# A change to a kernel

A Trainium2 kernel in raw Bass. Each change is traced through the code before it is run; then its result is given, and at the end why.

## The inputs

From the reference program:

~~~python
kernel_name = 'mk_decoder_preln_d2_seqx_r4_1bd807'
~~~

The reference program's inputs, by name, type and shape:

~~~text
x: float32 [8, 256, 256]
ctx_1024: float32 [8, 77, 256]
mask_1x1xSxS2_fk1: float32 [1, 1, 256, 77]
L0_attn_w_qkv: float32 [768, 256]
L0_attn_b_qkv: float32 [768]
L0_attn_qn_w: float32 [16]
L0_attn_kn_w: float32 [16]
L0_attn_w_proj: float32 [256, 256]
L0_attn_b_proj: float32 [256]
L0_xattn_Wq: float32 [256, 256]
L0_xattn_Wk: float32 [256, 256]
L0_xattn_Wv: float32 [256, 256]
L0_xattn_gq: float32 [16]
L0_xattn_bq: float32 [16]
L0_xattn_gk: float32 [16]
L0_xattn_bk: float32 [16]
L0_xattn_Wo: float32 [256, 256]
L0_xattn_bo: float32 [256]
L0_ffn_centroids: float32 [16, 256]
L0_ffn_expert_biases: float32 [16]
L0_ffn_Wr: float32 [16, 256, 256]
L0_ffn_br: float32 [16, 256]
L0_ffn_Ws: float32 [2, 256, 256]
L0_ffn_bs: float32 [2, 256]
L1_attn_Wq: float32 [256, 256]
L1_attn_bq: float32 [256]
L1_attn_Wk: float32 [256, 256]
L1_attn_bk: float32 [256]
L1_attn_Wv: float32 [256, 256]
L1_attn_bv: float32 [256]
L1_attn_Wo: float32 [256, 256]
L1_attn_bo: float32 [256]
L1_attn_head_mask: float32 [16]
L1_xattn_wq_w: float32 [256, 256]
L1_xattn_wq_b: float32 [256]
L1_xattn_wk_w: float32 [256, 256]
L1_xattn_wk_b: float32 [256]
L1_xattn_wv_w: float32 [256, 256]
L1_xattn_wv_b: float32 [256]
L1_xattn_dense_w: float32 [256, 256]
L1_xattn_dense_b: float32 [256]
L1_ffn_sim_matrix: float32 [256, 8]
L1_ffn_gates: float32 [8]
L1_ffn_q_proj: float32 [8, 256, 128]
L1_ffn_k_proj: float32 [8, 256, 128]
L1_ffn_v_proj: float32 [8, 256, 128]
L1_ffn_o_proj: float32 [8, 128, 256]
~~~

## The kernel

This version passes the check below. Parts that the changes do not touch are left out, as marked.

~~~python
import numpy as np
from contextlib import ExitStack, contextmanager
import concourse.bass as bass
from concourse import mybir
fp32 = mybir.dt.float32
bf16 = mybir.dt.bfloat16
ALU = mybir.AluOpType
ACT = mybir.ActivationFunctionType
AX = mybir.AxisListType
B, S, C = 8, 256, 256
SK = 77
H, DH = 16, 16
P = 128
T = B * S // P
PARTS = 6
LN_EPS = 1e-5
RMS_EPS = 1e-6
SCALE = DH ** -0.5
N_ROUTED = 16
N_ATTN = 8
TILES_OF = (slice(0, 1), slice(1, 3))
# ... lines 22 to 27 stand in the diff
        self.sem = sem
        self.per_batch = per_batch
        self.opening = opening
    def after(self, b, n):
        value = b * self.per_batch + n + self.opening
        assert isinstance(value, int) or value.min_val > 0
        return value
def wait_apart(engine):
    engine.nop(nofuse=True)
# ... lines 37 to 44 left out
def at(i, n=1):
    if isinstance(i, int):
        return slice(i, i + n)
    return bass.ds(i, n)
def self_attention(nc, shared, name, wqkv, bqkv, wo, qk_gain, at_end=None):
    x = shared.x
    with ExitStack() as ctx:
# ... lines 52 to 71 left out
        parts = [sb(f"parts_{n}", [P, 2 * H, PARTS, DH], bf16) for n in "qk"]
        stacks = [[sb(f"stack_{n}{u}", [P, H, S], bf16) for n in "qk"] for u in range(2)]
# ... lines 74 to 93 left out
        rstd_done = signal("rstd_done", 1)
# ... lines 95 to 99 left out
        qk_done = signal("qk_done", 2)
        v_done = signal("v_done", 1)
# ... lines 102 to 111 left out
        stack_in_psum = signal("stack_in_psum", 8)
        k_stack_done = signal("k_stack_done", 4)
        q_stack_done = signal("q_stack_done", 4)
# ... lines 115 to 119 left out
        max_t_done = signal("max_t_done", 1)
# ... lines 121 to 124 left out
        den_done = signal("den_done", 2)
        log_done = signal("log_done", 2)
        recip_done = signal("recip_done", 2)
        attn_done = signal("attn_done", 2)
        out_in_psum = signal("out_in_psum", 1)
        x_done = signal("x_done", 1, opening=1)
        ones_done = signal("ones_done", 4)
# ... lines 132 to 142 stand in the diff
                nc.gpsimd.tensor_scalar(var_eps[:, :], mean_var[:, :, 1], LN_EPS, None, ALU.add).then_inc(var_done.sem, 1)
                pool.wait_ge(var_done.sem, var_done.after(b, 1))
                nc.gpsimd.tensor_tensor(rstd[:, :], var_eps[:, :], shared.neg_half[:, 0:2], ALU.pow).then_inc(rstd_done.sem, 1)
            def split(b):
                for n in range(2):
                    pool.wait_ge(high_done.sem, high_done.after(b, n + 1))
                    high = parts[n][:, :, (0, 2)[n], :]
                    nc.gpsimd.tensor_tensor(rest[:, n], qk[:, n], high, ALU.subtract).then_inc(rest_done.sem, 1)
                for n in range(2):
                    pool.wait_ge(middle_done.sem, middle_done.after(b, n + 1))
# ... lines 153 to 162 stand in the diff
            split(B - 1)
            if at_end:
                at_end(pool)
        @block.sync
        def _(sp):
            def max_row(b, u):
                sp.wait_ge(max_t_done.sem, max_t_done.after(b, 1))
                for part in range(2):
                    row = PARTS * DH + part
                    sp.dma_start(stacks[u][0][row:row + 1], neg_max_t[part * H:(part + 1) * H, :]).then_inc(max_row_done.sem, 16)
# ... lines 173 to 175 left out
            sp.wait_ge(max_row_done.sem, max_row_done.after(B - 1, 32))
        @block.tensor
        def _(pe):
            def project(b):
                pe.wait_ge(xn_done.sem, xn_done.after(b, 2))
                for t in range(2):
                    for c in range(2):
# ... lines 183 to 188 stand in the diff
                                                wqkv[:, c, 0:2 * C], start=(c == 0), stop=(c == 1))
                    last.then_inc(qk_in_psum.sem, 1)
            def values(b):
                for t in range(2):
                    for c in range(2):
                        last = nc.tensor.matmul(v_bank[:, t, :], xn_t[:, c, t * P:(t + 1) * P],
                                                wqkv[:, c, 2 * C:3 * C], start=(c == 0), stop=(c == 1))
                last.then_inc(v_in_psum.sem, 1)
            def stack(b, u):
                for n in range(8):
# ... lines 199 to 202 left out
                    for h in range(4):
                        for t in range(2):
                            src = parts[which][:, t * H + 4 * (n % 4) + h].rearrange("p a d -> p (a d)")
                            last = nc.tensor.transpose(stack_bank(n)[0:PARTS * DH, h, t * P:(t + 1) * P], src, shared.ident_bf[:, :])
                    last.then_inc(stack_in_psum.sem, 1)
            def maxima(b, u, h):
                q, k = stacks[u]
                if h == 0:
                    pe.wait_ge(q_stack_done.sem, q_stack_done.after(b, 4))
                    pe.wait_ge(k_stack_done.sem, k_stack_done.after(b, 4))
                    pe.wait_ge(max_t_done.sem, max_t_done.after(b, 0))
                if h == 1:
                    pe.wait_ge(v_done.sem, v_done.after(b, 1))
                if h >= 2:
                    pe.wait_ge(max_done.sem, max_done.after(b, h - 1))
                for t in range(2):
                    last = nc.tensor.matmul(max_bank[h % 2][:, t, :], q[0:PARTS * DH, h, t * P:(t + 1) * P],
                                            k[0:PARTS * DH, h, :], start=True, stop=True)
                last.then_inc(max_in_psum.sem, 1)
            def max_transposed(b):
                pe.wait_ge(max_parts_done.sem, max_parts_done.after(b, 1))
                for t in range(2):
                    last = nc.tensor.transpose(neg_max_bank[0:2 * H, t * P:(t + 1) * P],
                                               neg_max_parts[:, t].rearrange("p a h -> p (a h)"), shared.ident_bf[:, :])
                last.then_inc(max_t_in_psum.sem, 1)
            def scores(b, u, p, left):
                q, k = stacks[u]
                if p == 0:
                    pe.wait_ge(max_row_done.sem, max_row_done.after(b, 32))
                    pe.wait_ge(q_stack_done.sem, q_stack_done.after(b, 4 * (1 + min(left, 1))))
                    pe.wait_ge(probs_done.sem, probs_done.after(b, 0))
                if p == 1:
                    pe.wait_ge(qk_done.sem, qk_done.after(b, 2 * (1 + min(left, 2))))
                if p >= 2:
                    pe.wait_ge(probs_done.sem, probs_done.after(b, p - 1))
                rows = PARTS * DH + 2
# ... lines 239 to 243 left out
            def weigh(b, u, g):
                if g % 2 == 0 and g == 0:
                    pe.wait_ge(v_done.sem, v_done.after(b, 1))
# ... lines 247 to 251 left out
                                                probs[:, (h // 2) % 4, h % 2, kt, :], start=(kt == 0), stop=(kt == 1))
                last.then_inc(attn_in_psum.sem, 1)
            def output(b):
                pe.wait_ge(attn_done.sem, attn_done.after(b, 2))
                for t in range(2):
                    for g in range(4):
# ... lines 258 to 276 stand in the diff
                    pe.wait_ge(probs_done.sem, probs_done.after(b, H // 2))
                    values(b + 2)
# ... lines 279 to 308 stand in the diff
                act.wait_ge(xn_t_in_psum.sem, xn_t_in_psum.after(b, 1))
                nc.scalar.activation(xn_t[:, :, :], xn_bank[:, :, :], ACT.Copy).then_inc(xn_t_done.sem, 1)
            def square(b):
                act.wait_ge(qk_done.sem, qk_done.after(b, 2))
                nc.scalar.activation(qk_sq[:, :], qk[:, :], ACT.Square).then_inc(sq_done.sem, 1)
            def head_rms(b):
                act.wait_ge(ms_done.sem, ms_done.after(b, 1))
                nc.scalar.activation(head_ln[:, :], head_ms[:, :], ACT.Ln, bias=shared.rms_eps[:, :], scale=1.0 / DH).then_inc(ln_ms_done.sem, 1)
                act.wait_ge(ln_ms_done.sem, ln_ms_done.after(b, 1))
                nc.scalar.activation(head_rs[:, :], head_ln[:, :], ACT.Exp, scale=-0.5).then_inc(head_rs_done.sem, 1)
            def high(b):
                if qk_gain is not None:
                    act.wait_ge(qk_scaled.sem, qk_scaled.after(b, 1))
                    act.wait_ge(q_gained.sem, q_gained.after(b, 1))
                else:
                    act.wait_ge(qk_done.sem, qk_done.after(b, 2))
# ... lines 325 to 328 left out
            def stack_k(b, u):
                for n in range(4):
                    act.wait_ge(stack_in_psum.sem, stack_in_psum.after(b, n + 1))
                    nc.scalar.activation(stacks[u][1][0:PARTS * DH, 4 * n:4 * n + 4, :], stack_bank(n)[0:PARTS * DH], ACT.Copy)\
                        .then_inc(k_stack_done.sem, 1)
            def max_transposed(b):
                act.wait_ge(max_t_in_psum.sem, max_t_in_psum.after(b, 1))
                nc.scalar.activation(neg_max_t[:, :], neg_max_bank[0:2 * H, :], ACT.Copy).then_inc(max_t_done.sem, 1)
            def reciprocal(b, pair):
                act.wait_ge(den_done.sem, den_done.after(b, pair + 1))
# ... lines 339 to 351 stand in the diff
                for p in range(H // 2):
                    act.wait_ge(scores_in_psum.sem, scores_in_psum.after(b, p + 1))
                    if p >= 4:
                        act.wait_ge(attn_in_psum.sem, attn_in_psum.after(b, p // 2 - 1))
                    nc.scalar.activation(probs[:, p % 4], prob_bank[p % 2][:, :], ACT.Exp, scale=SCALE).then_inc(probs_done.sem, 1)
                    if left >= 2 and p == 1 and qk_gain is not None:
                        head_rms(b + 2)
                    if left >= 2 and p == 3:
                        high(b + 2)
                    if p == 6:
                        reciprocal(b, 0)
                reciprocal(b, 1)
                if left >= 2:
                    stack_k(b + 2, u)
                if left >= 1:
# ... lines 367 to 376 stand in the diff
            for b in range(B - 4, B):
                batch(b, b % 2, min(3, B - 1 - b))
        @block.vector
        def _(dve):
            def moments(b):
                for t in range(2):
                    nc.vector.bn_stats(stats[:, t], x[:, at(2 * b + t), :]).then_inc(stats_done.sem, 1)
                for t in range(2):
                    dve.wait_ge(stats_done.sem, stats_done.after(b, t + 1))
                    wait_apart(dve)
                    nc.vector.bn_aggr(mean_var[:, t], stats[:, t]).then_inc(moments_done.sem, 1)
            def normalise(b):
                dve.wait_ge(rstd_done.sem, rstd_done.after(b, 1))
                dve.wait_ge(moments_done.sem, moments_done.after(b, 2))
                dve.wait_ge(xn_t_in_psum.sem, xn_t_in_psum.after(b, 0))
                for t in range(2):
                    nc.vector.tensor_scalar(xn[:, t], x[:, at(2 * b + t), :], mean_var[:, t, 0:1], rstd[:, t:t + 1],
                                            ALU.subtract, ALU.mult).then_inc(xn_done.sem, 1)
            def projected(b):
                for t in range(2):
                    dve.wait_ge(qk_in_psum.sem, qk_in_psum.after(b, t + 1))
                    nc.vector.tensor_tensor(qk[:, :, t * H:(t + 1) * H, :],
                                            prob_bank[1][:, t].rearrange("p a (h d) -> p a h d", d=DH),
                                            bqkv[:, 0:2 * C].rearrange("p (a h d) -> p a h d", a=2, d=DH), ALU.add).then_inc(qk_done.sem, 1)
            def values(b, u):
                dve.wait_ge(v_in_psum.sem, v_in_psum.after(b, 1))
                bias = bqkv[:, 2 * C:3 * C].rearrange("p (h d) -> p h d", d=DH).unsqueeze(1).broadcast_to([P, 2, H, DH])
                nc.vector.tensor_tensor(v[u][:, :, :, 0:DH], v_bank[:, :, :].rearrange("p t (h d) -> p t h d", d=DH), bias, ALU.add)\
                    .then_inc(v_done.sem, 1)
            def head_ms_sum(b):
                dve.wait_ge(sq_done.sem, sq_done.after(b, 1))
                nc.vector.tensor_reduce(head_ms[:, :], qk_sq[:, :].rearrange("p a h d -> p (a h) d"), AX.X, ALU.add).then_inc(ms_done.sem, 1)
            def head_rms(b):
# ... lines 410 to 414 left out
                nc.vector.tensor_tensor(qk[:, 0], qk[:, 0], qk_gain[:, :].unsqueeze(1).broadcast_to([P, 2 * H, DH]), ALU.mult)\
                    .then_inc(q_gained.sem, 1)
            def middle(b):
                for n in range(2):
                    dve.wait_ge(rest_done.sem, rest_done.after(b, n + 1))
                    first, step = ((3, 2), (0, 5))[n]
                    nc.vector.tensor_copy(parts[n][:, :, first:6:step, :], rest[:, n].unsqueeze(2).broadcast_to([P, 2 * H, 2, DH]))\
                        .then_inc(middle_done.sem, 1)
            def stack_q(b, u):
                for n in range(4):
                    dve.wait_ge(stack_in_psum.sem, stack_in_psum.after(b, n + 5))
                    nc.vector.tensor_copy(stacks[u][0][0:PARTS * DH, 4 * n:4 * n + 4, :], stack_bank(4 + n)[0:PARTS * DH])\
                        .then_inc(q_stack_done.sem, 1)
# ... lines 428 to 438 left out
                wait_apart(dve)
                nc.vector.stream_shuffle(den[:, pair], work_bank[pair][:, :, :], [DH] * 32).then_inc(den_done.sem, 1)
            def divide(b, pair):
                dve.wait_ge(recip_done.sem, recip_done.after(b, pair + 1))
                nc.vector.tensor_tensor(attn[:, pair], work_bank[pair][:, :, :], den[:, pair], ALU.mult).then_inc(attn_done.sem, 1)
            def residual(b):
# ... lines 445 to 464 stand in the diff
                    if left >= 2 and qk_gain is not None:
                        if p == 0:
# ... lines 467 to 472 stand in the diff
                        middle(b + 2)
                    if p == 5:
# ... lines 475 to 480 stand in the diff
                if left >= 2:
                    values(b + 2, u)
# ... lines 483 to 504 stand in the diff
    with ExitStack() as ctx:
        def sb(n, shape, dt=fp32):
            return ctx.enter_context(nc.sbuf_tensor(f"{name}_{n}", shape, dt))
        def ps(n, shape, dt=fp32):
            return ctx.enter_context(nc.psum_tensor(f"{name}_{n}", shape, dt))
        signals = []
# ... lines 511 to 527 left out
        parts = [sb("parts_q", [P, 2 * H, PARTS, DH], bf16), sb("parts_k", [P, H, PARTS, DH], bf16)]
        q_stack = sb("q_stack", [PARTS * DH, H, S], bf16)
        k_stack = sb("k_stack", [PARTS * DH, H, SK], bf16)
# ... lines 531 to 548 left out
        rstd_done = signal("rstd_done", 1)
# ... lines 550 to 555 left out
        qk_done = signal("qk_done", 2)
        v_done = signal("v_done", 1)
# ... lines 558 to 589 left out
        qk_ready = qk_done if masked else normed
# ... lines 591 to 605 left out
        def _(pool):
# ... lines 607 to 611 left out
            def normalise(b):
                pool.wait_ge(moments_done.sem, moments_done.after(b, 2))
                wait_apart(pool)
                nc.gpsimd.tensor_scalar(var_eps[:, :], mean_var[:, :, 1], LN_EPS, None, ALU.add).then_inc(var_done.sem, 1)
                pool.wait_ge(var_done.sem, var_done.after(b, 1))
                nc.gpsimd.tensor_tensor(rstd[:, :], var_eps[:, :], shared.neg_half[:, 0:2], ALU.pow).then_inc(rstd_done.sem, 1)
# ... lines 618 to 634 left out
            def batch(b, u, left=4):
                if masked:
                    shift(b)
                if left >= 4:
                    normalise(b + 4)
                if left >= 2:
                    split(b + 2, u)
            normalise(0)
            normalise(1)
            split(0, 0)
            normalise(2)
            split(1, 1)
            normalise(3)
            with pool.Fori(0, (B - 4) // 2) as pair:
                for u in range(2):
                    batch(pair * 2 + u, u)
            for b in range(B - 4, B):
                batch(b, b % 2, B - 1 - b)
# ... lines 653 to 655 left out
        def _(pe):
            def keys(b, u, values_before):
                pe.wait_ge(loaded[u].sem, 8 * (b - u) + 16)
                pe.wait_ge(v_done.sem, v_done.after(values_before, 0))
                pe.wait_ge(qk_done.sem, qk_done.after(b, 0))
# ... lines 661 to 663 left out
            def values(b, u, keys_before):
                pe.wait_ge(qk_done.sem, qk_done.after(keys_before, 2))
                for c in range(2):
                    last = nc.tensor.matmul(kv_bank[0:SK, C:2 * C], ctx_t[u][:, c, :], wkv[:, c, C:2 * C], start=(c == 0), stop=(c == 1))
                last.then_inc(v_in_psum.sem, 1)
            def transpose_xn(b):
                pe.wait_ge(xn_done.sem, xn_done.after(b, 2))
                pe.wait_ge(qk_done.sem, qk_done.after(b, 0))
# ... lines 672 to 681 left out
            def stack(b):
                pe.wait_ge(low_done.sem, low_done.after(b, 2))
                out = ring[0][:, :, :].bitcast(bf16)
                for h in range(H):
                    last = nc.tensor.transpose(out[0:PARTS * DH, h // 8, SK_PAD * (h % 8):SK_PAD * (h % 8) + SK],
                                               parts[1][0:SK, h].rearrange("p a d -> p (a d)"), shared.ident_bf[0:SK, 0:SK])
                last.then_inc(k_stack_in_psum.sem, 1)
                for half in range(2):
# ... lines 690 to 692 left out
                    for h in range(8):
                        for t in range(2):
                            last = nc.tensor.transpose(out[0:PARTS * DH, h // 4, S * (h % 4) + t * P:S * (h % 4) + (t + 1) * P],
# ... lines 696 to 732 left out
            def weigh(b, u, g):
                if g == 0:
                    pe.wait_ge(x_done.sem, x_done.after(b, 0))
                    pe.wait_ge(v_done.sem, v_done.after(b, 1))
# ... lines 737 to 741 left out
            def output(b):
                pe.wait_ge(attn_done.sem, attn_done.after(b, 2))
                for t in range(2):
                    for g in range(4):
                        last = nc.tensor.matmul(work_bank[0][:, t, :], attn[:, g // 2, g % 2, t * P:(t + 1) * P], wo[:, g, :],
                                                start=(g == 0), stop=(g == 3))
                last.then_inc(out_in_psum.sem, 1)
            def batch(b, u, left=4):
# ... lines 750 to 773 left out
                if left >= 1:
                    pe.wait_ge(probs_done.sem, probs_done.after(b, 4))
                    stack(b + 1)
                if left >= 2:
                    values(b + 2, u, b + 2 + min(left - 2, 1))
                output(b)
# ... lines 780 to 782 left out
            for b in range(3):
# ... lines 784 to 786 left out
                if b < 2:
                    values(b, b, b)
                if b == 1:
                    stack(0)
            with pe.Fori(0, (B - 4) // 2) as pair:
                for u in range(2):
                    batch(pair * 2 + u, u)
            for b in range(B - 4, B):
                batch(b, b % 2, B - 1 - b)
        @block.scalar
        def _(act):
            def xn_transposed(b):
                act.wait_ge(xn_t_in_psum.sem, xn_t_in_psum.after(b, 1))
                nc.scalar.activation(xn_t[:, :, :], q_bank[:, :, :], ACT.Copy).then_inc(xn_t_done.sem, 1)
            def projected(b, u):
                act.wait_ge(q_in_psum.sem, q_in_psum.after(b, 1))
                if not (isinstance(b, int) and b < 2):
                    act.wait_ge(rest_done.sem, rest_done.after(b - 1, 0))
                nc.scalar.activation(qk[u][:, 0:2 * H, :], q_bank[:, :, :].rearrange("p t (h d) -> p (t h) d", d=DH), ACT.Copy)\
                    .then_inc(qk_done.sem, 1)
                act.wait_ge(k_in_psum.sem, k_in_psum.after(b, 1))
                nc.scalar.activation(qk[u][0:SK, 2 * H:3 * H, :], kv_bank[0:SK, 0:C].rearrange("p (h d) -> p h d", d=DH), ACT.Copy)\
                    .then_inc(qk_done.sem, 1)
            def square(b, u):
                act.wait_ge(centred.sem, centred.after(b, 1))
                nc.scalar.activation(qk_sq[:, :, :], qk[u][:, :, :], ACT.Square).then_inc(sq_done.sem, 1)
# ... lines 813 to 820 left out
            def high(b, u):
                act.wait_ge(qk_ready.sem, qk_ready.after(b, n_qk_ready))
                for n in range(2):
                    first = (0, 2)[n]
                    heads = (2 * H, H)[n]
                    nc.scalar.activation(parts[n][:, :, first:first + 3, :], qk[u][:, HEADS_OF[n]].unsqueeze(2).broadcast_to([P, heads, 3, DH]),
                                         ACT.Copy).then_inc(high_done.sem, 1)
            def stack_k(b):
                act.wait_ge(k_stack_in_psum.sem, k_stack_in_psum.after(b, 1))
                src = ring[0][:, :, :].bitcast(bf16)[0:PARTS * DH].rearrange("p a (h s) -> p (a h) s", s=SK_PAD)
                nc.scalar.activation(k_stack[:, :, :], src[:, :, 0:SK], ACT.Copy).then_inc(k_stack_done.sem, 1)
            def stack_q(b):
                act.wait_ge(q_stack_in_psum.sem, q_stack_in_psum.after(b, 2))
                nc.scalar.activation(q_stack[:, 8:16, :], ring[0][:, :, :].bitcast(bf16)[0:PARTS * DH].rearrange("p a (h s) -> p (a h) s", s=S),
                                     ACT.Copy).then_inc(q_high_stack_done.sem, 1)
# ... lines 836 to 858 left out
            def batch(b, u, left=4):
                if masked:
                    if left >= 3:
                        xn_transposed(b + 3)
# ... lines 863 to 868 left out
                else:
# ... lines 870 to 872 left out
                    if left >= 3:
                        xn_transposed(b + 3)
                    sigmoids(b, (2, 3))
                    if left >= 3:
                        projected(b + 3, 1 - u)
                    copy_attn(b)
                    if left >= 3:
                        square(b + 3, 1 - u)
                if left >= 1:
                    stack_k(b + 1)
                    stack_q(b + 1)
                if left >= 2:
                    high(b + 2, u)
            act.wait_ge(zeros_done.sem, 4)
            for b in range(2):
                xn_transposed(b)
                if not masked:
                    projected(b, b)
                    square(b, b)
                    head_rs_of(b)
                if b == 0:
                    high(0, 0)
            stack_k(0)
            stack_q(0)
            high(1, 1)
            xn_transposed(2)
            if not masked:
                projected(2, 0)
                square(2, 0)
            with act.Fori(0, (B - 4) // 2) as pair:
                for u in range(2):
                    batch(pair * 2 + u, u)
            for b in range(B - 4, B):
                batch(b, b % 2, B - 1 - b)
        @block.vector
        def _(dve):
            def moments(b):
                for t in range(2):
                    nc.vector.bn_stats(stats[:, t], x[:, at(2 * b + t), :]).then_inc(stats_done.sem, 1)
                for t in range(2):
                    dve.wait_ge(stats_done.sem, stats_done.after(b, t + 1))
                    wait_apart(dve)
                    nc.vector.bn_aggr(mean_var[:, t], stats[:, t]).then_inc(moments_done.sem, 1)
            def normalise(b):
                dve.wait_ge(rstd_done.sem, rstd_done.after(b, 1))
                dve.wait_ge(moments_done.sem, moments_done.after(b, 2))
                dve.wait_ge(xn_t_in_psum.sem, xn_t_in_psum.after(b, 0))
                for t in range(2):
                    nc.vector.tensor_scalar(xn[:, t], x[:, at(2 * b + t), :], mean_var[:, t, 0:1], rstd[:, t:t + 1],
                                            ALU.subtract, ALU.mult).then_inc(xn_done.sem, 1)
            def values(b, u):
                dve.wait_ge(v_in_psum.sem, v_in_psum.after(b, 1))
                v_src = kv_bank[0:SK, C:2 * C].rearrange("p (h d) -> p h d", d=DH)
                if masked:
                    nc.vector.tensor_tensor(v[u][:, :, 0:DH], v_src, bqkv[0:SK, 2 * C:3 * C].rearrange("p (h d) -> p h d", d=DH), ALU.add)\
                        .then_inc(v_done.sem, 1)
                else:
                    nc.vector.tensor_copy(v[u][:, :, 0:DH], v_src).then_inc(v_done.sem, 1)
            def projected(b, u):
                dve.wait_ge(k_in_psum.sem, k_in_psum.after(b, 1))
                if not (isinstance(b, int) and b < 2):
                    dve.wait_ge(rest_done.sem, rest_done.after(b - 1, 0))
                nc.vector.tensor_tensor(qk[u][0:SK, 2 * H:3 * H, :], kv_bank[0:SK, 0:C].rearrange("p (h d) -> p h d", d=DH),
                                        bqkv[0:SK, C:2 * C].rearrange("p (h d) -> p h d", d=DH), ALU.add).then_inc(qk_done.sem, 1)
                dve.wait_ge(q_in_psum.sem, q_in_psum.after(b, 1))
                nc.vector.tensor_tensor(qk[u][:, 0:2 * H, :].rearrange("p (t h) d -> p t (h d)", t=2), q_bank[:, :, :],
                                        bqkv[:, 0:C].unsqueeze(1).broadcast_to([P, 2, C]), ALU.add).then_inc(qk_done.sem, 1)
            def centre(b, u):
                dve.wait_ge(qk_done.sem, qk_done.after(b, 2))
# ... lines 942 to 956 left out
            def middle(b):
# ... lines 958 to 963 left out
            def stack_q(b):
                dve.wait_ge(q_stack_in_psum.sem, q_stack_in_psum.after(b, 1))
                nc.vector.tensor_copy(q_stack[:, 0:8, :], ring[1][:, :, :].bitcast(bf16)[0:PARTS * DH].rearrange("p a (h s) -> p (a h) s", s=S))\
                    .then_inc(q_low_stack_done.sem, 1)
# ... lines 968 to 983 left out
            def residual(b):
                dve.wait_ge(out_in_psum.sem, out_in_psum.after(b, 1))
                xb = x[:, at(2 * b, 2), :]
                nc.vector.tensor_tensor(xb, work_bank[0][:, :, :], xb, ALU.add).then_inc(x_done.sem, 1)
            def batch(b, u, left=4):
                if masked:
                    for n in range(4):
                        mask_scores(b, n)
                    if left >= 4:
                        moments(b + 4)
                    if left >= 3:
                        projected(b + 3, 1 - u)
                    if left >= 4:
                        normalise(b + 4)
# ... lines 998 to 1001 left out
                else:
                    if left >= 2:
                        head_norm(b + 2, u)
                    if left >= 4:
                        moments(b + 4)
                    if left >= 3:
                        centre(b + 3, 1 - u)
                    if left >= 4:
                        normalise(b + 4)
                    if left >= 3:
                        sum_squares(b + 3)
                if left >= 1:
                    stack_q(b + 1)
                if left >= 2:
                    values(b + 2, u)
                residual(b)
                if left >= 2:
                    middle(b + 2)
            def front(b):
                if masked:
                    projected(b, b % 2)
                if b < 2:
                    values(b, b % 2)
                moments(b + 1)
                normalise(b + 1)
# ... lines 1027 to 1032 left out
            moments(0)
            normalise(0)
            front(0)
            middle(0)
            front(1)
            stack_q(0)
            middle(1)
            front(2)
            with dve.Fori(0, (B - 4) // 2) as pair:
                for u in range(2):
                    batch(pair * 2 + u, u)
            for b in range(B - 4, B):
                batch(b, b % 2, B - 1 - b)
def shared_and_routed_experts(nc, shared, name, centroids, bias, wr, ws, wb):
    x = shared.x
    with ExitStack() as ctx:
# ... lines 1049 to 1084 left out
        rstd_done = signal("rstd_done", 1)
# ... lines 1086 to 1107 left out
        def _(pool):
# ... lines 1109 to 1118 left out
            def normalise(b):
                pool.wait_ge(moments_done.sem, moments_done.after(b, 2))
                wait_apart(pool)
                nc.gpsimd.tensor_scalar(var_eps[:, :], mean_var[:, :, 1], LN_EPS, None, ALU.add).then_inc(var_done.sem, 1)
                pool.wait_ge(var_done.sem, var_done.after(b, 1))
                nc.gpsimd.tensor_tensor(rstd[:, :], var_eps[:, :], shared.neg_half[:, 0:2], ALU.pow).then_inc(rstd_done.sem, 1)
            with pool.Fori(0, B) as b:
                normalise(b)
        @block.tensor
        def _(pe):
# ... lines 1129 to 1163 left out
            def batch(b, u, left=1):
# ... lines 1165 to 1176 left out
            with pe.Fori(0, (B - 2) // 2) as pair:
                for u in range(2):
                    batch(pair * 2 + u, u)
            batch(B - 2, 0)
            batch(B - 1, 1, 0)
        @block.scalar
        def _(act):
            def front(b, u):
# ... lines 1185 to 1192 left out
            with act.Fori(0, B // 2) as pair:
                for u in range(2):
                    front(pair * 2 + u, u)
        @block.vector
        def _(dve):
            def moments(b):
# ... lines 1199 to 1204 left out
            def normalise(b, u):
                dve.wait_ge(rstd_done.sem, rstd_done.after(b, 1))
                dve.wait_ge(moments_done.sem, moments_done.after(b, 2))
                for t in range(2):
                    nc.vector.tensor_scalar(un[u][:, t], x[:, at(2 * b + t), :], mean_var[:, t, 0:1], rstd[:, t:t + 1],
                                            ALU.subtract, ALU.mult).then_inc(u_done.sem, 1)
# ... lines 1211 to 1249 left out
            def residual(b):
                dve.wait_ge(acc_done.sem, acc_done.after(b + 1, 0))
                xb = x[:, at(2 * b, 2), :]
                nc.vector.tensor_tensor(xb, xb, acc[:, :, :], ALU.add).then_inc(x_done.sem, 1)
            def batch(b, u, left=1):
                if left:
                    moments(b + 1)
                start_acc(b, u)
                if left:
                    normalise(b + 1, 1 - u)
# ... lines 1260 to 1265 left out
                residual(b)
            dve.wait_ge(constants_done.sem, 8)
            moments(0)
            normalise(0, 0)
            route(0)
            gate(0, 0)
            with dve.Fori(0, (B - 2) // 2) as pair:
                for u in range(2):
                    batch(pair * 2 + u, u)
            batch(B - 2, 0)
            batch(B - 1, 1, 0)
def attention_of_experts(nc, shared, name, sim, gate, wq, wk, wv, wo, causal):
    x = shared.x
    with ExitStack() as ctx:
# ... lines 1280 to 1350 left out
        rstd_done = signal("rstd_done", 1)
# ... lines 1352 to 1385 left out
        v_done = signal("v_done", 1)
# ... lines 1387 to 1400 left out
        def _(pool):
# ... lines 1402 to 1414 left out
            def normalise(b):
                pool.wait_ge(moments_done.sem, moments_done.after(b, 2))
                wait_apart(pool)
                nc.gpsimd.tensor_scalar(var_eps[:, :], mean_var[:, :, 1], LN_EPS, None, ALU.add).then_inc(var_done.sem, 1)
                pool.wait_ge(var_done.sem, var_done.after(b, 1))
                nc.gpsimd.tensor_tensor(rstd[:, :], var_eps[:, :], shared.neg_half[:, 0:2], ALU.pow).then_inc(rstd_done.sem, 1)
# ... lines 1421 to 1426 left out
            normalise(0)
            unit_columns()
            token_norms(0)
            normalise(1)
            token_norms(1)
            with pool.Fori(2, B) as b:
                normalise(b)
                token_norms(b)
        @block.tensor
        def _(pe):
# ... lines 1437 to 1473 left out
            def project_v(b, u):
                pe.wait_ge(v_done.sem, v_done.after(b, 0))
# ... lines 1476 to 1493 left out
            def weigh(b):
                pe.wait_ge(probs_t_done.sem, probs_t_done.after(b, 1))
                pe.wait_ge(v_done.sem, v_done.after(b, 1))
# ... lines 1497 to 1499 left out
            def output(b, n):
# ... lines 1501 to 1509 left out
            def front(b):
                transpose_u(b)
                route(b)
                transpose_experts(b)
                for n in range(N_ATTN // 2):
                    spread(b, n)
            def batch(b, u, left=2):
# ... lines 1517 to 1531 left out
                for n in range(N_ATTN):
                    output(b, n)
# ... lines 1534 to 1543 left out
            front(0)
# ... lines 1545 to 1547 left out
            front(1)
            with pe.Fori(0, (B - 2) // 2) as pair:
                for u in range(2):
                    batch(pair * 2 + u, u)
            batch(B - 2, 0, 1)
            batch(B - 1, 1, 0)
        @block.scalar
        def _(act):
            def square(b):
                for t in range(2):
                    act.wait_ge(u_done.sem, u_done.after(b, t + 1))
                    nc.scalar.activation(un_sq[:, t, :], un[:, t, :], ACT.Square, accum_out=norm_sq[:, t:t + 1]).then_inc(sq_done.sem, 1)
# ... lines 1560 to 1582 left out
            def copy_v(b):
                act.wait_ge(v_in_psum.sem, v_in_psum.after(b, 1))
                nc.scalar.activation(v[:, :, :], qkv_bank[2][:, :].rearrange("p (t c) -> p t c", t=2), ACT.Copy).then_inc(v_done.sem, 1)
# ... lines 1586 to 1591 left out
            def front(b):
                square(b)
                copy_u_t(b)
                copy_experts_t(b)
                route_softmax_exps(b)
            def batch(b, left=2):
                exponentials(b)
                if left >= 2:
                    square(b + 2)
# ... lines 1601 to 1615 left out
            front(0)
# ... lines 1617 to 1619 left out
            front(1)
            with act.Fori(0, B - 2) as b:
                batch(b)
            batch(B - 2, 1)
            batch(B - 1, 0)
        @block.vector
        def _(dve):
            def moments(b):
# ... lines 1628 to 1634 left out
            def normalise(b):
                dve.wait_ge(rstd_done.sem, rstd_done.after(b, 1))
# ... lines 1637 to 1680 left out
            def mask_inputs(b, u, n):
                dve.wait_ge(mask_in_psum.sem, mask_in_psum.after(b, n + 1))
                if n == 0 and not (isinstance(b, int) and b < 2):
# ... lines 1684 to 1721 left out
            def front(b, u):
                moments(b)
                normalise(b)
# ... lines 1725 to 1728 left out
            def batch(b, u, left=2):
                score_maxima(b)
                if left >= 2:
                    normalise(b + 2)
# ... lines 1733 to 1741 left out
                if left >= 3:
                    moments(b + 3)
            dve.wait_ge(constants_done.sem, 4)
            moments(0)
# ... lines 1746 to 1752 left out
            normalise(0)
# ... lines 1754 to 1757 left out
            front(1, 1)
            moments(2)
            with dve.Fori(0, (B - 4) // 2) as pair:
                for u in range(2):
                    batch(pair * 2 + u, u, 3)
            for b in range(B - 4, B):
                batch(b, b % 2, min(3, B - 1 - b))
LEAST = float(np.finfo(np.float32).min)
def decoder(nc, w, out, first=1, last=6):
    with ExitStack() as ctx:
# ... lines 1768 to 1798 left out
        qk_gain = sb("a0_qk_gain", [P, DH])
# ... lines 1800 to 1849 left out
        with nc.Block() as block:
# ... lines 1851 to 1855 left out
            def _(pool):
# ... lines 1857 to 1872 left out
                nc.gpsimd.tensor_tensor(qk_gain[:, :], gain[:, 0], gain[:, 1], ALU.mult).then_inc(prepared, 1)
# ... lines 1874 to 1889 left out
        if first <= 1 <= last:
            self_attention(nc, shared, "a0", qk_gain=qk_gain, at_end=prepare_routed, **a0)
# ... lines 1892 to 1911 left out
        if first <= 4 <= last:
            self_attention(nc, shared, "a1", qk_gain=None, **a1)
# ... lines 1914 to 1929 left out
def laid_out(inputs):
# ... lines 1931 to 1933 left out
    def per_head(w, bias):
        o = np.zeros((4, 2 * DH, 4, w.shape[0]), w.dtype)
        o[:, 0:DH] = w.T.reshape(4, 4, DH, w.shape[0]).transpose(1, 2, 0, 3)
        if bias is not None:
# ... lines 1938 to 1941 left out
    a = {
# ... lines 1943 to 1946 left out
        "a0_gain": np.stack([f["L0_attn_qn_w"], f["L0_attn_kn_w"]]),
# ... lines 1948 to 1964 left out
        "x0_gain": np.stack([f["L0_xattn_gq"], f["L0_xattn_gq"], f["L0_xattn_gk"]]),
        "x0_offset": np.stack([f["L0_xattn_bq"], f["L0_xattn_bq"], f["L0_xattn_bk"]]),
# ... lines 1967 to 1985 left out
~~~

## The check

Each version is built for the chip and then run in the instruction-level simulator with its race detector on. The run must end, and the outputs must be finite and agree with the reference within bounds. A version can fail by a data race, a semaphore race, a deadlock, NaN or inf, wrong values, a read of memory that it has not written, or a refusal by the build. The simulator fills memory that was never written with NaN and refuses most reads of bytes that still belong to an earlier tile.

## Change 1, to the kernel above

~~~diff
--- before.py
+++ after.py
@@ -22,6 +22,8 @@
 NORM_EPS = 1e-12
 SK_PAD = 128
 HEADS_OF = (slice(0, 2 * H), slice(2 * H, 3 * H))
+FIRST_STEPS, LATER_STEPS = range(2), range(2, H // 2)
+SPLIT_STEP = 9
 LN_EXP_TABLES = "natural_log_exp_and_others"
 class Signal:
     def __init__(self, sem, per_batch, opening=0):
@@ -132,11 +134,6 @@
         block = layer_block(ctx, nc, signals)
         @block.gpsimd
         def _(pool):
-            for u in range(2):
-                nc.gpsimd.memset(stacks[u][1][PARTS * DH:P], 1.0).then_inc(ones_done.sem, 1)
-                pool.wait_ge(ones_done.sem, 2 * u + 1)
-                nc.gpsimd.memset(v[u][:, :, :, DH:2 * DH], 1.0).then_inc(ones_done.sem, 1)
-                pool.wait_ge(ones_done.sem, 2 * u + 2)
             def normalise(b):
                 pool.wait_ge(moments_done.sem, moments_done.after(b, 2))
                 wait_apart(pool)
@@ -153,10 +150,16 @@
                     nc.gpsimd.tensor_tensor(parts[n][:, :, (4, 1)[n], :], rest[:, n], parts[n][:, :, (3, 0)[n], :],
                                             ALU.subtract).then_inc(low_done.sem, 1)
             normalise(0)
+            normalise(1)
+            pool.wait_ge(rstd_done.sem, rstd_done.after(1, 1))
+            for u in range(2):
+                nc.gpsimd.memset(stacks[u][1][PARTS * DH:P], 1.0).then_inc(ones_done.sem, 1)
+                pool.wait_ge(ones_done.sem, 2 * u + 1)
+                nc.gpsimd.memset(v[u][:, :, :, DH:2 * DH], 1.0).then_inc(ones_done.sem, 1)
+                pool.wait_ge(ones_done.sem, 2 * u + 2)
             split(0)
-            normalise(1)
+            normalise(2)
             split(1)
-            normalise(2)
             with pool.Fori(0, B - 3) as b:
                 normalise(b + 3)
                 split(b + 2)
@@ -183,6 +186,8 @@
                         last = nc.tensor.transpose(xn_bank[:, c, t * P:(t + 1) * P], xn[:, t, c * P:(c + 1) * P], shared.ident[:, :])
                 last.then_inc(xn_t_in_psum.sem, 1)
                 pe.wait_ge(xn_t_done.sem, xn_t_done.after(b, 1))
+                if isinstance(b, int) and b == 1:
+                    pe.wait_ge(qk_done.sem, qk_done.after(b, 0))
                 for t in range(2):
                     for c in range(2):
                         last = nc.tensor.matmul(prob_bank[1][:, t].rearrange("p a s -> p (a s)"), xn_t[:, c, t * P:(t + 1) * P],
@@ -258,19 +263,21 @@
                         last = nc.tensor.matmul(work_bank[0][:, t, :], attn[:, g // 2, g % 2, t * P:(t + 1) * P], wo[:, g, :],
                                                 start=(g == 0), stop=(g == 3))
                 last.then_inc(out_in_psum.sem, 1)
-            def main(b, u, left):
-                for p in range(H // 2):
+            def main(b, u, steps, left=3):
+                for p in steps:
                     scores(b, u, p, left)
                     if left >= 1:
                         maxima(b + 1, 1 - u, 2 * p)
                         maxima(b + 1, 1 - u, 2 * p + 1)
+                    if p == 0 and not (isinstance(b, int) and b == 0):
+                        output(b - 1)
                     if p == 2:
                         pe.wait_ge(x_done.sem, x_done.after(b, 0))
                     if p % 2 == 0 and p >= 2:
                         weigh(b, u, p // 2 - 1)
+            def batch(b, u, left=3):
+                main(b, u, LATER_STEPS, left)
                 weigh(b, u, 3)
-            def batch(b, u, left=3):
-                main(b, u, left)
                 if left >= 1:
                     pe.wait_ge(max_done.sem, max_done.after(b + 1, H))
                 if left >= 2:
@@ -279,30 +286,39 @@
                     stack(b + 2, u)
                 if left >= 1:
                     max_transposed(b + 1)
-                output(b)
                 if left >= 3:
                     pe.wait_ge(max_t_done.sem, max_t_done.after(b + 1, 1))
                     pe.wait_ge(q_stack_done.sem, q_stack_done.after(b + 2, 2))
                     project(b + 3)
+                if left >= 1:
+                    main(b + 1, 1 - u, FIRST_STEPS, min(3, B - 2 - b) if isinstance(b, int) else 3)
             for opened in (probs_done, x_done):
                 pe.sem_inc(opened.sem, 1)
-            pe.wait_ge(ones_done.sem, 4)
-            for b in range(2):
-                project(b)
-                values(b)
-                stack(b, b)
-                pe.wait_ge(v_done.sem, v_done.after(b, 1))
-                pe.wait_ge(q_stack_done.sem, q_stack_done.after(b, 4))
-            project(2)
+            project(0)
+            values(0)
+            project(1)
+            pe.wait_ge(qk_done.sem, qk_done.after(1, 2))
+            stack(0, 0)
+            pe.wait_ge(v_done.sem, v_done.after(0, 1))
+            values(1)
+            pe.wait_ge(v_done.sem, v_done.after(1, 1))
             for h in range(H):
                 maxima(0, 0, h)
+                if h == SPLIT_STEP:
+                    stack(1, 1)
             pe.wait_ge(max_done.sem, max_done.after(0, H))
             max_transposed(0)
+            pe.wait_ge(max_t_done.sem, max_t_done.after(0, 1))
+            pe.wait_ge(q_stack_done.sem, q_stack_done.after(1, 2))
+            project(2)
+            pe.wait_ge(ones_done.sem, 4)
+            main(0, 0, FIRST_STEPS)
             with pe.Fori(0, (B - 4) // 2) as pair:
                 for u in range(2):
                     batch(pair * 2 + u, u)
             for b in range(B - 4, B):
                 batch(b, b % 2, min(3, B - 1 - b))
+            output(B - 1)
         @block.scalar
         def _(act):
             def xn_transposed(b):
@@ -339,13 +355,6 @@
                 nc.scalar.activation(log_den[:, pair], den[:, pair], ACT.Ln).then_inc(log_done.sem, 1)
                 act.wait_ge(log_done.sem, log_done.after(b, pair + 1))
                 nc.scalar.activation(den[:, pair], log_den[:, pair], ACT.Exp, scale=-1.0).then_inc(recip_done.sem, 1)
-            def front(b, u):
-                xn_transposed(b)
-                if qk_gain is not None:
-                    square(b)
-                    head_rms(b)
-                high(b)
-                stack_k(b, u)
             def batch(b, u, left=3):
                 if left >= 2 and qk_gain is not None:
                     square(b + 2)
@@ -367,10 +376,23 @@
                     max_transposed(b + 1)
                 if left >= 3:
                     xn_transposed(b + 3)
-            front(0, 0)
-            front(1, 1)
+            xn_transposed(0)
+            if qk_gain is not None:
+                square(0)
+            xn_transposed(1)
+            if qk_gain is not None:
+                head_rms(0)
+            high(0)
+            if qk_gain is not None:
+                square(1)
+            stack_k(0, 0)
+            if qk_gain is not None:
+                head_rms(1)
+            act.wait_ge(stack_in_psum.sem, stack_in_psum.after(0, 8))
+            high(1)
+            stack_k(1, 1)
+            max_transposed(0)
             xn_transposed(2)
-            max_transposed(0)
             with act.Fori(0, (B - 4) // 2) as pair:
                 for u in range(2):
                     batch(pair * 2 + u, u)
@@ -445,20 +467,10 @@
                 dve.wait_ge(out_in_psum.sem, out_in_psum.after(b, 1))
                 xb = x[:, at(2 * b, 2), :]
                 nc.vector.tensor_tensor(xb, work_bank[0][:, :, :], xb, ALU.add).then_inc(x_done.sem, 1)
-            def front(b, u):
-                moments(b)
-                normalise(b)
-                projected(b)
-                values(b, u)
-                if qk_gain is not None:
-                    head_ms_sum(b)
-                    head_rms(b)
-                middle(b)
-                stack_q(b, u)
-            def batch(b, u, left=3):
-                if left >= 3:
-                    moments(b + 3)
-                for p in range(H // 2):
+            def main(b, u, steps, left=3):
+                for p in steps:
+                    if p == 0 and left >= 3:
+                        moments(b + 3)
                     if left >= 1:
                         maximum(b + 1, 2 * p)
                         maximum(b + 1, 2 * p + 1)
@@ -467,6 +479,8 @@
                             head_ms_sum(b + 2)
                         if p == 2:
                             head_rms(b + 2)
+                    if p == 0 and not (isinstance(b, int) and b == 0):
+                        residual(b - 1)
                     if left >= 3 and p == 1:
                         normalise(b + 3)
                     if left >= 2 and p == 6:
@@ -475,6 +489,8 @@
                         denominator(b, 0)
                     if p == 7:
                         divide(b, 0)
+            def batch(b, u, left=3):
+                main(b, u, LATER_STEPS, left)
                 if left >= 1:
                     max_parts(b + 1)
                 denominator(b, 1)
@@ -483,22 +499,44 @@
                 divide(b, 1)
                 if left >= 2:
                     stack_q(b + 2, u)
-                residual(b)
                 if left >= 3:
                     projected(b + 3)
-            front(0, 0)
-            front(1, 1)
+                if left >= 1:
+                    main(b + 1, 1 - u, FIRST_STEPS, min(3, B - 2 - b) if isinstance(b, int) else 3)
+            moments(0)
+            normalise(0)
+            moments(1)
+            normalise(1)
+            projected(0)
+            values(0, 0)
+            if qk_gain is not None:
+                head_ms_sum(0)
+                head_rms(0)
+            middle(0)
+            projected(1)
+            if qk_gain is not None:
+                head_ms_sum(1)
+            stack_q(0, 0)
             moments(2)
+            values(1, 1)
+            if qk_gain is not None:
+                head_rms(1)
             normalise(2)
-            projected(2)
             for h in range(H):
                 maximum(0, h)
+                if h == SPLIT_STEP - 3:
+                    middle(1)
+                if h == SPLIT_STEP:
+                    stack_q(1, 1)
             max_parts(0)
+            projected(2)
+            main(0, 0, FIRST_STEPS)
             with dve.Fori(0, (B - 4) // 2) as pair:
                 for u in range(2):
                     batch(pair * 2 + u, u)
             for b in range(B - 4, B):
                 batch(b, b % 2, min(3, B - 1 - b))
+            residual(B - 1)
 def cross_attention(nc, shared, name, ctx_dram, wq, wkv, wo, bqkv=None, mask=None, gain=None, offset=None, at_end=None):
     x = shared.x
     masked = mask is not None
~~~

### Trace

1. The diff, in order.
- Constants `FIRST_STEPS` = 0,1, `LATER_STEPS` = 2..7, `SPLIT_STEP` = 9.
- Pool: the four ones memsets (`stacks[u][1][96:128]`, `v[u][..., DH:2*DH]`, `ones_done`) move behind `normalise(1)`. New order: normalise 0, 1, memsets, split 0, normalise 2, split 1.
- PE `project`: for integer b == 1, a wait on `qk_done` before `prob_bank[1]` is written.
- PE: `main` takes `steps`. `output(b-1)` moves into p == 0 of the next batch. `batch` runs steps 2..7, then steps 0,1 of b+1. The prologue is interleaved and `output(B-1)` closes.
- ACT: `front` is replaced by an interleaved prologue.
- DVE: the same split of `main`, with `residual(b-1)` at p == 0, a new prologue, and `residual(B-1)` at the end.

2. Pool order. `normalise(1)` waits `moments_done` >= 4. DVE issues moments(0), normalise(0), moments(1), and normalise(0) waits `rstd_done` >= 1. So the fourth moments increment follows both Pool's read of `var_eps` for batch 0 and DVE's read of `rstd`; the Trainium skill gives the Vector queue as strict FIFO. `normalise(2)` rests on moments(2), which stands behind DVE normalise(1). No overwrite is early.

3. Ones memsets. Could a reader come first? The ones rows are read by `scores` with `rows = PARTS * DH + 2`, and the ones columns of `v` by `weigh`. PE has `pe.wait_ge(ones_done.sem, 4)` directly before `main(0, 0, FIRST_STEPS)`. The early `maxima(0, ...)` read only `k[0:PARTS * DH]`. ACT's `stack_k` writes partitions 0..95 against the memset's 96..127, and DVE `values` writes columns 0:DH against DH:2*DH. All disjoint. The added `rstd_done` wait (value 2) follows both pow instructions in Pool's own stream, so it is met.

4. Prologue, batches 0 and 1 through xn.
- PE project(0) waits `xn_done` 2, transposes, waits `xn_t_done` 1, and writes `prob_bank[1]`. values(0) follows.
- DVE normalise(1) waits `xn_t_in_psum` >= 1, which project(0) gives, so `xn` is free.
- PE project(1) waits `xn_done` 4. Its transposes overwrite `xn_bank` after `xn_t_done` 1. ACT overwrites `xn_t` at `xn_t_in_psum` 2, which lies behind values(0), the last reader of batch 0.
- `qk_done.after(1, 0)` = 2: both reads of `prob_bank[1]` by projected(0) are over before the matmuls of batch 1.
- ACT runs xn_transposed(0), square(0), xn_transposed(1). square(0) needs `qk_done` 2, from DVE projected(0), which comes after DVE normalise(1) and needs only PE project(0). No cycle.

5. `qk`, `rest` and `parts`. DVE projected(1) overwrites `qk` after middle(0), which waited `rest_done` 2. Each rest needed `high_done`, so ACT and Pool have finished reading `qk`. ACT high(1) overwrites `parts` after the new wait `stack_in_psum.after(0, 8)`, so all transposes of stack(0) are done. DVE middle(1) and Pool's low follow from high(1). ACT square(1) overwrites `qk_sq` after head_rms(0), whose `ms_done` wait covers head_ms_sum(0). DVE head_rms(1) changes `qk` after head_ms_sum(1) waited `sq_done` 2. For a1, with `qk_gain=None`, high waits `qk_done` directly. Closed in both modes.

6. Progress of the middle. PE waits `qk_done` 4, then stack(0,0). DVE after projected(1) does head_ms_sum(1), which needs square(1); ACT has that before stack_k(0,0). ACT head_rms(1) needs `ms_done` 2, which DVE gives before stack_q(0,0). PE values(1) follows `v_done` 1; DVE values(0,0) stands even before projected(1). DVE values(1,1) follows stack_q(0,0), and PE waits `v_done` 2 before maxima. If `v_bank` shares a bank with `max_bank[1]`, as the wait at h == 1 suggests, this wait covers batch 1 too.

7. Banks of `stack_bank` and the waits inside `stack` are left out. The printed waits point to the probability banks: `project(b + 3)` waits only two q stacks and `scores` p == 0 waits all four. stack(0) writes after projected(1) has read `prob_bank[1]`. stack(1,1) comes after maxima(0,0), which waited `q_stack_done` 4 and `k_stack_done` 4, so every evacuation of stack(0) is finished. project(2) waits `q_stack_done.after(1, 2)` = 6 and `max_t_done` 1, exactly the form of the steady batch.

8. Is `h == SPLIT_STEP` a deadlock? PE maxima(0,9) needs `max_done` 8. stack(1,1) then needs Pool's low of batch 1, and so middle(1), which DVE issues after maximum(0,6). Pool's split(1) stands behind normalise(2), fed by moments(2), earlier on DVE. DVE then does maxima 7, 8, 9, all issued by PE before the stack, and stack_q(1,1) last. PE goes on to maxima(0,10), needing `max_done` 9. ACT high(1), stack_k(1,1) feed the stack. No cycle.

9. End of prologue. PE: max_transposed(0), project(2), main(0). DVE: max_parts(0), projected(2), main(0), whose p == 1 normalise(3) needs `xn_t_in_psum` 3 from project(2). ACT: max_transposed(0), xn_transposed(2), then square(2) at the head of batch(0). DVE head_ms_sum(2) waits on that square, which waits on projected(2), earlier on DVE. `scores` p == 0 needs `probs_done` 1, the PE increment; p == 1 needs `qk_done` 6, from projected(2). All met.

10. Middle trip, b = 2, u = 0. Steps 2..7 run, then weigh 3, values(4), stack(4), max_transposed(3), project(5), and main(3, 1). Its p == 0 scores need `q_stack_done.after(3, 8)`, stack_q(4) on DVE; p == 1 needs projected(5), which DVE does before main(3). `probs` slots 0..3 are rewritten only after scores of b = 3, issued behind weigh(2, 3); PE matmuls complete in program order per the Trainium skill.

11. The moved output. output(2) writes `work_bank[0]` after `attn_done` 6, so divide has read it. residual(2) reads it and raises `x_done` to 4; PE waits `x_done.after(3, 0)` = 4 at p == 2, before weigh(3, 0) writes the bank. divide(3, 0) cannot overwrite `attn` before output(2) has read it, because its chain starts at weigh(3, ...), behind output(2). Could project(5), now ahead of output(2), harm a shared bank? Its wait on `q_stack_done.after(4, 2)` lies behind divide(2, 1) on DVE, so both work banks have already been read by the divides; xn_t_done then closes `xn_bank` before output(2).

12. Last trips and indices. The register loop ends at b = 3 with main(4, left=3), as batch(4) has. Then main(5) gets 2, main(6) gets 1, main(7) gets 0, matching `min(3, B - 1 - b)` of each batch. PE and DVE use the same numbers. batch(7) starts no further main; output(7) and residual(7) run once. output(0)..output(6) come from p == 0. The guard for b == 0 is false only in the prologue call. `after` in the loop has minimum 2 for `attn_done` and 1 for `out_in_psum`, so the assertion holds. moments reaches batch 7 at main(4), reading rows of `x` that residual has not touched.

13. Weighing. No fault was found; pairings of waits and order agree on all four compute engines. The riskiest new access is the write of stack(1,1) between maxima 9 and 10, closed by the `q_stack_done` and `k_stack_done` waits in maxima(0, 0). What stays open is the hidden bank aliasing, where the printed waits fit the new order. The forecast is a pass.

Verdict before the run: it passes the check (chance of passing: 86 in 100).

### Result

The version passed the check.

## Why change 1 passed

A near version failed with a data race:

~~~text
PsumBankConflict: PSUM bank conflict (core 0): PE WRITE(a1_prob_bank1) and the earlier DVE READ(a1_prob_bank1) both use PSUM bank 4, partitions 0-31, and nothing orders them: the earlier instruction is DVE instruction #893 and engine PE is only synchronized with DVE instructions through #892.
Prior Instruction I-7891 : DVE TensorTensor wait:S[a1_qk_in_psum]>=1 out=[dt.float32@a1_qk_set:[[1024, 128], [512, 2], [1, 256]]] in=[dt.float32@a1_prob_bank1_set:[[1024, 128], [1, 512]], dt.float32@a1_bqkv_set:[[768, 128], [1, 512]]] op=AluOpType.add  update:S[a1_qk_done]++1
[cut]
~~~

From that version to this one:

~~~diff
--- before.py
+++ after.py
@@ -187,4 +187,6 @@
                 last.then_inc(xn_t_in_psum.sem, 1)
                 pe.wait_ge(xn_t_done.sem, xn_t_done.after(b, 1))
+                if isinstance(b, int) and b == 1:
+                    pe.wait_ge(qk_done.sem, qk_done.after(b, 0))
                 for t in range(2):
                     for c in range(2):
@@ -387,4 +389,5 @@
             if qk_gain is not None:
                 head_rms(1)
+            act.wait_ge(stack_in_psum.sem, stack_in_psum.after(0, 8))
             high(1)
             stack_k(1, 1)
~~~

The easiest place to break was `project(1)`, which the new prologue issues right after `values(0)`. It overwrites `prob_bank[1]`, which DVE's `projected(0)` reads. The old prologue had `stack(0, 0)` and waits on `v_done` and `q_stack_done` between the two projections, and DVE meets those only after `projected(0)`.

Now `pe.wait_ge(qk_done.sem, qk_done.after(b, 0))` at b == 1 demands 2, the two increments of `projected(0)`.

The near version lacks that line. Its message names the PE write of `a1_prob_bank1` against DVE #893, whose wait `S[a1_qk_in_psum]>=1` marks the t = 0 read of batch 0. PE was ordered only through #892, likely the second `xn` write of `normalise(1)`, reached by `xn_done` 4. `xn_t_done` 2 adds nothing in a1, because `qk_gain=None` leaves no `square(0)` before ACT's `xn_transposed(1)`. In a0 that `square(0)` waits `qk_done` 2, so the code orders the pair by that route.

The rule comes from the message: a PE write and an earlier DVE read of one bank and partitions need an order. The Trainium skill's PSUM page gives the same pairing as a collision on the chip; the near version on a chip is not run.

The trace in hindsight. The forecast was right. Step 4 decided it: "`qk_done.after(1, 0)` = 2: both reads of `prob_bank[1]` by projected(0) are over", the very pair of the message. It did not add that in a1 ACT has no `square(0)`, so this wait is the only printed order there. Step 13 ranked `stack(1,1)` as riskiest, while the near run points to `project(1)`. Steps 6, 7 and 11 leaned on bank aliasing that the left-out lines hold; the pass settles that doubt for the checker, not for the chip.

To carry over. When a prologue is interleaved so that a second matmul group follows the first into one PSUM bank, check that PE waits on the increment of the instruction that reads the first group, or on one that can only come after that read is complete, separately for each mode that drops instructions such as `square`.
